# A change to a kernel

A Trainium2 kernel in Tile for eight cores. Each change is traced through the code before it is run; then its result is given, and at the end why.

## The reference

~~~python
import numpy as np
import jax
import jax.numpy as jnp
def _softmax(x, axis=-1):
    return jax.nn.softmax(x, axis=axis)
def _gelu(x):
    return jax.nn.gelu(x, approximate=True)
def _silu(x):
    return jax.nn.silu(x)
def _sigmoid(x):
    return jax.nn.sigmoid(x)
def _layernorm(x, axis=-1, eps=1e-05):
    m = jnp.mean(x, axis=axis, keepdims=True)
    v = jnp.var(x, axis=axis, keepdims=True)
    return (x - m) / jnp.sqrt(v + eps)
def _scatter_add(tgt, idx, src, axis=0):
    return tgt.at[idx].add(src)
def _segment_sum(src, seg, n):
    return jax.ops.segment_sum(src, seg, n)
kernel_name = 'mk_seq_preln_d1_jaxref_r8_8ba3ef'
def setup_float32(seed: int=0):
    np.random.seed(seed)
    _w = jnp.asarray
    def _L0_attn_setup():
        import jax, jax.numpy as jnp
        import numpy as np
        B, S, IN_DIM, D_MODEL, NUM_HEADS = (4, 256, 128, 128, 16)
        HEAD_DIM = D_MODEL // NUM_HEADS
        CAUSAL = True
        NEG = -9000000000000000.0
        def _xavier(key, shape):
            fan_out, fan_in = shape
            limit = (6.0 / (fan_in + fan_out)) ** 0.5
            return jax.random.uniform(key, shape, jnp.float32, -limit, limit)
        key = jax.random.key(0)
        ks = jax.random.split(key, 5)
        x = jax.random.normal(ks[0], (B, S, IN_DIM), jnp.float32)
        Wq = _xavier(ks[1], (D_MODEL, IN_DIM))
        Wk = _xavier(ks[2], (D_MODEL, IN_DIM))
        Wv = _xavier(ks[3], (D_MODEL, IN_DIM))
        Wo = _xavier(ks[4], (D_MODEL, D_MODEL))
        bq = jnp.zeros((D_MODEL,), jnp.float32)
        bk = jnp.zeros((D_MODEL,), jnp.float32)
        bv = jnp.zeros((D_MODEL,), jnp.float32)
        bo = jnp.zeros((D_MODEL,), jnp.float32)
        return {'x': x, 'Wq': Wq, 'bq': bq, 'Wk': Wk, 'bk': bk, 'Wv': Wv, 'bv': bv, 'Wo': Wo, 'bo': bo}
    _L0_attn_in = _L0_attn_setup()
    def _L0_ffn_setup():
        import jax, jax.numpy as jnp
        import numpy as np
        D_MODEL, FF_DIM = (128, 256)
        N_SHARED, N_ROUTED, TOP_K = (1, 8, 2)
        BATCH, SEQ = (2, 256)
        key = jax.random.key(0)
        ks = jax.random.split(key, 8)
        init = lambda k, shape: jax.random.normal(k, shape, jnp.float32) * 0.02
        x = jax.random.normal(ks[0], (BATCH, SEQ, D_MODEL), jnp.float32)
        Wg = init(ks[1], (D_MODEL, N_ROUTED))
        Ws1 = init(ks[2], (D_MODEL, FF_DIM))
        Ws3 = init(ks[3], (D_MODEL, FF_DIM))
        Ws2 = init(ks[4], (FF_DIM, D_MODEL))
        We1 = init(ks[5], (N_ROUTED, D_MODEL, FF_DIM))
        We3 = init(ks[6], (N_ROUTED, D_MODEL, FF_DIM))
        We2 = init(ks[7], (N_ROUTED, FF_DIM, D_MODEL))
        return {'x': x, 'Wg': Wg, 'Ws1': Ws1, 'Ws3': Ws3, 'Ws2': Ws2, 'We1': We1, 'We3': We3, 'We2': We2}
    _L0_ffn_in = _L0_ffn_setup()
    _d = {'L0_attn_x': _L0_attn_in['x'], 'L0_attn_Wq': _L0_attn_in['Wq'], 'L0_attn_bq': _L0_attn_in['bq'], 'L0_attn_Wk': _L0_attn_in['Wk'], 'L0_attn_bk': _L0_attn_in['bk'], 'L0_attn_Wv': _L0_attn_in['Wv'], 'L0_attn_bv': _L0_attn_in['bv'], 'L0_attn_Wo': _L0_attn_in['Wo'], 'L0_attn_bo': _L0_attn_in['bo'], 'L0_ffn_Wg': _L0_ffn_in['Wg'], 'L0_ffn_Ws1': _L0_ffn_in['Ws1'], 'L0_ffn_Ws3': _L0_ffn_in['Ws3'], 'L0_ffn_Ws2': _L0_ffn_in['Ws2'], 'L0_ffn_We1': _L0_ffn_in['We1'], 'L0_ffn_We3': _L0_ffn_in['We3'], 'L0_ffn_We2': _L0_ffn_in['We2']}
    _x0 = _d['L0_attn_x']
    _d['L0_attn_x'] = jax.random.normal(jax.random.fold_in(jax.random.key(0), 1), (4, 1024, 128), dtype=_x0.dtype)
    del _x0
    return _d
def reference_float32(L0_attn_x, L0_attn_Wq, L0_attn_bq, L0_attn_Wk, L0_attn_bk, L0_attn_Wv, L0_attn_bv, L0_attn_Wo, L0_attn_bo, L0_ffn_Wg, L0_ffn_Ws1, L0_ffn_Ws3, L0_ffn_Ws2, L0_ffn_We1, L0_ffn_We3, L0_ffn_We2):
    def _L0_attn_ref(x, Wq, bq, Wk, bk, Wv, bv, Wo, bo):
        import jax, jax.numpy as jnp
        import numpy as np
        B, S, IN_DIM, D_MODEL, NUM_HEADS = (4, 256, 128, 128, 16)
        HEAD_DIM = D_MODEL // NUM_HEADS
        CAUSAL = True
        NEG = -9000000000000000.0
        def _xavier(key, shape):
            fan_out, fan_in = shape
            limit = (6.0 / (fan_in + fan_out)) ** 0.5
            return jax.random.uniform(key, shape, jnp.float32, -limit, limit)
        batch, seq, _ = x.shape
        q = x @ Wq.T + bq
        k = x @ Wk.T + bk
        v = x @ Wv.T + bv
        def split(t):
            return t.reshape(batch, seq, NUM_HEADS, HEAD_DIM).transpose(0, 2, 1, 3)
        q, k, v = (split(q), split(k), split(v))
        scores = jnp.einsum('bhqd,bhkd->bhqk', q, k) / jnp.sqrt(jnp.float32(HEAD_DIM))
        if CAUSAL:
            mask = jnp.tril(jnp.ones((seq, seq), bool))
            scores = jnp.where(mask, scores, jnp.float32(NEG))
        attn = jax.nn.softmax(scores, axis=-1)
        out = jnp.einsum('bhqk,bhkd->bhqd', attn, v)
        out = out.transpose(0, 2, 1, 3).reshape(batch, seq, D_MODEL)
        return out @ Wo.T + bo
    def _L0_ffn_ref(x, Wg, Ws1, Ws3, Ws2, We1, We3, We2):
        import jax, jax.numpy as jnp
        import numpy as np
        D_MODEL, FF_DIM = (128, 256)
        N_SHARED, N_ROUTED, TOP_K = (1, 8, 2)
        BATCH, SEQ = (2, 256)
        B, S, d = x.shape
        E = Wg.shape[1]
        xf = x.reshape(-1, d)
        T = xf.shape[0]
        gates = jax.nn.sigmoid(xf @ Wg)
        vals, idx = jax.lax.top_k(gates, TOP_K)
        vals = vals / vals.sum(axis=-1, keepdims=True)
        w = jnp.zeros((T, E), x.dtype).at[jnp.arange(T)[:, None], idx].add(vals)
        shared = jax.nn.silu(xf @ Ws1) * (xf @ Ws3) @ Ws2
        h = jax.nn.silu(jnp.einsum('td,edf->tef', xf, We1)) * jnp.einsum('td,edf->tef', xf, We3)
        routed = jnp.einsum('tef,efd,te->td', h, We2, w)
        out = (shared + routed) / (N_SHARED + TOP_K)
        return out.reshape(B, S, d)
    x = L0_attn_x
    x = x + _L0_attn_ref(_layernorm(x, axis=-1), L0_attn_Wq, L0_attn_bq, L0_attn_Wk, L0_attn_bk, L0_attn_Wv, L0_attn_bv, L0_attn_Wo, L0_attn_bo)
    x = x + _L0_ffn_ref(_layernorm(x, axis=-1), L0_ffn_Wg, L0_ffn_Ws1, L0_ffn_Ws3, L0_ffn_Ws2, L0_ffn_We1, L0_ffn_We3, L0_ffn_We2)
    return x
_drawn_inputs = setup_float32
def setup_float32(seed=0):
    import zlib
    import numpy as np
    out = dict(_drawn_inputs(seed))
    spreads = {'L0_attn_bq': (0.0, 0.664),
     'L0_attn_bk': (0.0, 0.8),
     'L0_attn_bv': (0.0, 0.1),
     'L0_attn_bo': (0.0, 0.1)}
    factors = {'L0_ffn_Wg': 8.0,
     'L0_ffn_Ws1': 8.0,
     'L0_ffn_Ws3': 8.0,
     'L0_ffn_Ws2': 8.0,
     'L0_ffn_We1': 8.0,
     'L0_ffn_We3': 8.0,
     'L0_ffn_We2': 8.0}
    for name, (base, spread) in spreads.items():
        noise = np.random.default_rng([zlib.crc32(name.encode()), seed]).standard_normal(out[name].shape)
        drawn = base * np.exp(spread * noise) if base else spread * noise
        out[name] = jnp.asarray(drawn.astype(out[name].dtype))
    for name, factor in factors.items():
        out[name] = (out[name] * factor).astype(out[name].dtype)
    return out
def setup_inputs():
    return {k: jnp.asarray(v).astype(jnp.bfloat16) for k, v in setup_float32(0).items()}
def reference(**inputs):
    out = reference_float32(**{k: v.astype(jnp.float32) for k, v in inputs.items()})
    return jax.tree.map(lambda v: v.astype(jnp.bfloat16), out)
~~~

## The kernel

This version passes the check below.

~~~python
from contextlib import ExitStack
import ml_dtypes
import numpy as np
from concourse import bass, mybir
BF = mybir.dt.bfloat16
FH = mybir.dt.float16
F32 = mybir.dt.float32
ACT = mybir.ActivationFunctionType
ALU = mybir.AluOpType
ENG = mybir.EngineType
EPS = 1e-5
H, NS = 16, 4
MASKED = -60000.0
SCALE = 1.0 / float(np.sqrt(8.0))
def input_shard_spec():
    return {"L0_attn_x": (("core_a", "core_b"), None, None)}
def kernel(tc, ins, outs):
    nc = tc.nc
    out = outs[0]
    x = ins["L0_attn_x"]
    par = nc.gpsimd.partition_id() & 1
    par_pe = {}
    k = np.arange(128)[:, None]
    i = np.arange(64)[None, :]
    masks = np.stack([np.where(k <= 2 * i + p, 0.0, MASKED) for p in range(2)], 0).astype(np.float16)
    mask_d = nc.inline_tensor(masks, name="causal_masks")
    hm = np.zeros((128, H, 128), np.float16)
    for h in range(H):
        hm[8 * h : 8 * h + 8, h, :] = 1.0
    hm_d = nc.inline_tensor(hm, name="head_masks")
    eyes = np.stack([np.eye(128, dtype=ml_dtypes.bfloat16).view(np.float16), np.eye(128, dtype=np.float16)], 1)
    id_d = nc.inline_tensor(eyes, name="idents_bf_fh")
    sel = np.zeros((128, 8, 128), np.float16)
    for e in range(8):
        sel[e, e, :] = 1.0
    sel_d = nc.inline_tensor(sel, name="expert_sel")
    with ExitStack() as st:
        cp = st.enter_context(tc.sbuf_pool(name="const", bufs=1))
        wk = st.enter_context(tc.sbuf_pool(name="work", bufs=2))
        pp = st.enter_context(tc.sbuf_pool(name="probs", bufs=8))
        sm = st.enter_context(tc.sbuf_pool(name="small", bufs=4))
        psS = st.enter_context(tc.psum_pool(name="psS", bufs=3))
        psA = st.enter_context(tc.psum_pool(name="psA", bufs=1))
        tl = st.enter_context(tc.sbuf_pool(name="tail", bufs=8))
        x4 = st.enter_context(tc.sbuf_pool(name="x2", bufs=NS))
        x_sb = cp.tile([128, 8, 128], BF, name="x_sb")
        xv = x[0].rearrange("(s p) d -> p s d", p=128)
        idents = cp.tile([128, 2, 128], FH, name="idents")
        ident, idh = idents[:, 0, :].bitcast(BF), idents[:, 1, :]
        wraw = cp.tile([128, 4, 128], BF, name="wraw")
        bqk = cp.tile([128, 2], BF, name="bqk")
        hmask = cp.tile([128, H, 128], FH, name="hmask")
        bvo = cp.tile([128, 2, 128], BF, name="bvo")
        cmask = cp.tile([128, 64], FH, name="cmask")
        xq = cp.tile([128, NS, 128], BF, name="xq")
        wg = cp.tile([128, 8], BF, name="wg")
        esel = cp.tile([128, 8, 128], FH, name="esel")
        wgtw = [cp.tile([128, 128], FH, name=f"wgtw{j}") for j in range(NS)]
        w1 = cp.tile([128, 9, 256], BF, name="w1")
        w3 = cp.tile([128, 9, 256], BF, name="w3")
        w2 = cp.tile([128, 9, 2, 128], BF, name="w2")
        def attn_in(nm):
            return ins["L0_attn_" + nm]
        def ffn_in(nm):
            return ins["L0_ffn_" + nm]
        nc.sync.dma_start(out=x_sb[:, 0:2, :], in_=xv[:, 0:2, :])
        nc.scalar.dma_start(out=idents[:], in_=id_d[:, :, :])
        nc.sync.dma_start(out=wraw[:, 0, :], in_=attn_in("Wq")[:, :])
        nc.scalar.dma_start(out=wraw[:, 1, :], in_=attn_in("Wk")[:, :])
        nc.sync.dma_start(out=bqk[:, 0:1], in_=attn_in("bq")[:, None])
        nc.sync.dma_start(out=bqk[:, 1:2], in_=attn_in("bk")[:, None])
        nc.sync.dma_start(out=hmask[:, 0:8, :], in_=hm_d[:, 0:8, :])
        nc.gpsimd.dma_start(out=cmask[:], in_=mask_d[bass.ds(par, 1), :, :].rearrange("o k i -> (o k) i"))
        nc.sync.dma_start(out=x_sb[:, 2:4, :], in_=xv[:, 2:4, :])
        nc.sync.dma_start(out=wraw[:, 2, :], in_=attn_in("Wv")[:, :])
        nc.sync.dma_start(out=bvo[:, 0, :], in_=attn_in("bv")[None, :].to_broadcast([128, 128]))
        nc.sync.dma_start(out=hmask[:, 8:16, :], in_=hm_d[:, 8:16, :])
        nc.sync.dma_start(out=x_sb[:, 4:8, :], in_=xv[:, 4:8, :])
        nc.sync.dma_start(out=wraw[:, 3, :], in_=attn_in("Wo")[:, :])
        nc.sync.dma_start(out=bvo[:, 1, :], in_=attn_in("bo")[None, :].to_broadcast([128, 128]))
        nc.gpsimd.dma_start(
            out=xq[:], in_=x[0].rearrange("(j p t) d -> p j t d", p=128, t=2)[:, :, bass.ds(par, 1), :].rearrange("p j t d -> p j (t d)")
        )
        nc.sync.dma_start(out=wg[:], in_=ffn_in("Wg")[:, :])
        nc.sync.dma_start(out=esel[:], in_=sel_d[:, :, :])
        nc.sync.dma_start(out=w1[:, 8, :], in_=ffn_in("Ws1")[:, :])
        nc.sync.dma_start(out=w3[:, 8, :], in_=ffn_in("Ws3")[:, :])
        nc.sync.dma_start(out=w2[:, 8], in_=ffn_in("Ws2").rearrange("(c f) d -> f c d", f=128))
        nc.sync.dma_start(out=w1[:, 0:8, :], in_=ffn_in("We1").rearrange("e d f -> d e f"))
        nc.sync.dma_start(out=w3[:, 0:8, :], in_=ffn_in("We3").rearrange("e d f -> d e f"))
        for c in range(2):
            nc.sync.dma_start(out=w2[:, 0:8, c, :], in_=ffn_in("We2").rearrange("e (c f) d -> c f e d", f=128)[c])
        euler = cp.tile([128, 8], F32, name="euler")
        nhalf = cp.tile([128, 8], F32, name="nhalf")
        vaug = cp.tile([128, 8, H, 9], BF, name="vaug")
        bqkf = cp.tile([128, 2], F32, name="bqkf")
        idf = cp.tile([128, 128], F32, name="idf")
        wT = cp.tile([128, 3, 128], BF, name="wT")
        woT = cp.tile([128, 128], F32, name="woT")
        epst = cp.tile([128, 1], F32, name="epst")
        xn = cp.tile([128, 8, 128], FH, name="xn")
        xT = cp.tile([128, 8, 128], FH, name="xT")
        kT = cp.tile([128, 8, 128], FH, name="kT")
        qm = [cp.tile([128, H, 128], FH, name=f"qm{j}") for j in range(NS)]
        mv = cp.tile([128, 8, 2], F32, name="mv")
        rstd = cp.tile([128, 8], F32, name="rstd")
        xb = cp.tile([128, NS, 128], F32, name="xb")
        osb = [cp.tile([128, 128], BF, name=f"osb{j}") for j in range(NS)]
        every = [cp.tile([128, 8, 128], BF, name=f"every{j}") for j in range(NS)]
        xTq = xT[:].rearrange("p s t -> p (s t)").rearrange("p (j i t) -> p j i t", j=NS, t=2)
        sched = ExitStack()
        sched.enter_context(tc.manual_schedule(engines={ENG.PE, ENG.Activation, ENG.DVE, ENG.Pool}))
        qs = {}
        def bn(src, mvt):
            stt = sm.tile([128, 6], F32, name="bnst")
            nc.vector.bn_stats(stt[:], src)
            nc.vector.bn_aggr(mvt, stt[:])
        sts = {}
        def p_stats1(j):
            sts[j] = sm.tile([128, 2, 6], F32, name="bnst2")
            for n in range(2):
                nc.vector.bn_stats(sts[j][:, n, :], x_sb[:, 2 * j + n, :])
        def p_stats2(j):
            for n in range(2):
                nc.vector.bn_aggr(mv[:, 2 * j + n, :], sts[j][:, n, :])
        def p_stats(j):
            p_stats1(j)
            p_stats2(j)
        def p_rstd_pool(j):
            sl = slice(2 * j, 2 * j + 2)
            ve = sm.tile([128, 2], F32, name="ve")
            nc.vector.tensor_scalar_add(ve[:], mv[:, sl, 1], EPS)
            nc.gpsimd.tensor_tensor(rstd[:, sl], ve[:], nhalf[:, 0:2], ALU.pow)
        def p_xn(j, eng):
            for s in (2 * j, 2 * j + 1):
                eng.tensor_scalar(xn[:, s, :], x_sb[:, s, :], mv[:, s, 0:1], rstd[:, s : s + 1], ALU.subtract, ALU.mult)
        def p_slot():
            return psS.tile([128, 2, 512], F32, tag="S", name="pro")
        def p_xT_mm(j, slot=None):
            pt = (slot or p_slot())[:, 0, 0:128].bitcast(FH).rearrange("p (s t) -> p s t", s=2)
            for s in (2 * j, 2 * j + 1):
                nc.tensor.transpose(pt[:, s - 2 * j, :], xn[:, s, :], idh)
            return pt
        def p_xT_cp(j, pt):
            nc.vector.tensor_copy(xT[:, 2 * j : 2 * j + 2, :], pt)
        def p_qk_mm(j, slot=None):
            pk = (slot or p_slot())[:, 0, :]
            nc.tensor.matmul(pk[:, 0:128], wT[:, 0, :], xTq[:, j, :, bass.ds(par_pe[0], 1)], start=True, stop=True)
            nc.tensor.matmul(pk[:, 256:512], wT[:, 1, :], xT[:, 2 * j : 2 * j + 2, :], start=True, stop=True)
            return pk
        def p_qk_cp(j, pk):
            q = wk.tile([128, 128], FH, name="q")
            qs[j] = q
            nc.vector.tensor_scalar_add(q[:], pk[:, 0:128], bqkf[:, 0:1])
            kp = pk[:, 256:512].rearrange("p (s t) -> p s t", s=2)
            kt = kT[:, 2 * j : 2 * j + 2, :]
            if j < 2:
                nc.scalar.activation(kt, kp, ACT.Identity, bias=bqkf[:, 1:2])
            else:
                nc.vector.tensor_scalar_add(kt, kp, bqkf[:, 1:2])
        def p_qm(j, eng, h0, n):
            eng.tensor_tensor(qm[j][:, h0 : h0 + n, :], qs[j][:].unsqueeze(1).to_broadcast([128, n, 128]), hmask[:, h0 : h0 + n, :], ALU.mult)
        def p_v_mm(j, slot=None):
            pv_ = (slot or p_slot())[:, 1, 0:256].rearrange("p (s t) -> p s t", s=2)
            for s in (2 * j, 2 * j + 1):
                nc.tensor.matmul(pv_[:, s - 2 * j, :], xT[:, s, :], wT[:, 2, :], start=True, stop=True)
            return pv_
        def p_v_cp(j, pv_):
            for s in (2 * j, 2 * j + 1):
                nc.vector.tensor_tensor(
                    vaug[:, s, :, 0:8],
                    pv_[:, s - 2 * j, :].rearrange("p (h d) -> p h d", h=H),
                    bvo[:, 0, :].rearrange("p (h d) -> p h d", h=H),
                    ALU.add,
                )
        def p_wT_mm(n, slot=None):
            pw = (slot or p_slot())[:, 0, 256:320].bitcast(BF)
            nc.tensor.transpose(pw, wraw[:, n, :], ident)
            return pw
        def p_wT_cp(n, pw):
            nc.vector.tensor_copy(woT[:] if n == 3 else wT[:, n, :], pw)
        units = []
        for j in range(NS):
            order = [2 * j, 2 * j + 1] + list(range(2 * j))
            for kb in order:
                if kb == 2 * j + 1:
                    units.append((j, kb, list(range(16)), 64))
                else:
                    units.append((j, kb, list(range(8)), 0))
                    units.append((j, kb, list(range(8, 16)), 0))
        n_u = len(units)
        s_tiles, p_tiles, pv_t = {}, {}, {}
        last_of = {j: max(u for u in range(n_u) if units[u][0] == j) for j in range(NS)}
        pv_left = {j: sum(len(un[2]) for un in units if un[0] == j) for j in range(NS)}
        pv_first = {j: True for j in range(NS)}
        def e_qk(u):
            j, kb, heads, c0 = units[u]
            n = len(heads)
            s = psS.tile([128, 1024], F32, tag="S", name="S")
            s_tiles[u] = s
            for g in range(2):
                hs = heads[g * n // 2 : (g + 1) * n // 2]
                m = kb >= 2 * j
                nc.tensor.matmul(
                    s[:, 512 * g : 512 * (g + 1)], kT[:, kb, :], qm[j][:, hs[0] : hs[-1] + 1, c0:128], start=True, stop=not m
                )
                if m:
                    sv = s[:, 512 * g : 512 * (g + 1)].rearrange("p (h q) -> p h q", h=n // 2)[:, :, 0:64]
                    nc.tensor.matmul(sv, idh, cmask[:].unsqueeze(1).to_broadcast([128, n // 2, 64]), start=False, stop=True)
        def e_exp(u):
            j, kb, heads, c0 = units[u]
            n, w = len(heads), 128 - c0
            p = pp.tile([128, n, w], BF, tag="P", name="P")
            p_tiles[u] = p
            nc.scalar.activation(p[:], s_tiles.pop(u)[:].rearrange("p (h q) -> p h q", h=n), ACT.Exp, scale=SCALE)
        def e_pv(u):
            j, kb, heads, c0 = units[u]
            if j not in pv_t:
                pv_t[j] = psA.tile([128, H, 9], F32, tag="pv", name="pv")
            p = p_tiles.pop(u)
            for a, h in enumerate(heads):
                pv_left[j] -= 1
                nc.tensor.matmul(
                    pv_t[j][c0:128, h, :], p[:, a, :], vaug[:, kb, h, :], start=pv_first[j], stop=pv_left[j] == 0, skip_group_check=True
                )
                pv_first[j] = False
        x1s, x2Ts, ys = {}, {}, {}
        def misc(shape, dt, name, j=0):
            return psA.tile(shape, dt, tag="pv" if j == NS - 1 else "misc", name=name)
        attn = {}
        def normalise(j):
            pv = pv_t[j]
            rl = sm.tile([128, H], F32, name="rl")
            a = wk.tile([128, H, 8], F32, name="a")
            attn[j] = a
            return [
                lambda: nc.vector.reciprocal(rl[:], pv[:, :, 8]),
                lambda: nc.vector.tensor_tensor(a[:], pv[:, :, 0:8], rl[:].unsqueeze(2).to_broadcast([128, H, 8]), ALU.mult),
            ]
        def g_post(j):
            a = attn[j]
            yield []
            pt = misc([128, 128], F32, "pat", j)
            nc.tensor.transpose(pt[:], a[:].rearrange("p h d -> p (h d)"), idf[:])
            yield None
            aT = wk.tile([128, 128], F32, name="aT")
            yield [lambda: nc.vector.tensor_copy(aT[:], pt[:])]
            po = misc([128, 128], F32, "po", j)
            nc.tensor.matmul(po[:], aT[:], woT[:], start=True, stop=True)
            yield None
            x1 = tl.tile([128, 128], F32, tag="x1", name="x1")
            x1s[j] = x1
            mv2 = sm.tile([128, 2], F32, name="mv2")
            stt = sm.tile([128, 6], F32, name="bnst")
            ve = sm.tile([128, 1], F32, name="ve2")
            yield [
                lambda: nc.vector.tensor_tensor(x1[:], po[:], xb[:, j, :], ALU.add),
                lambda: nc.vector.bn_stats(stt[:], x1[:]),
                lambda: nc.vector.bn_aggr(mv2[:], stt[:]),
                lambda: nc.vector.tensor_scalar_add(ve[:], mv2[:, 1:2], EPS),
            ]
            r2 = sm.tile([128, 1], F32, name="r2")
            nc.gpsimd.tensor_tensor(r2[:], ve[:], nhalf[:, 0:1], ALU.pow)
            yield None
            xn2 = wk.tile([128, 128], FH, name="xn2")
            x2T = x4.tile([128, 9, 128], FH, tag="x2T", name="x2T")
            x2Ts[j] = x2T
            yield [lambda: nc.vector.tensor_scalar(xn2[:], x1[:], mv2[:, 0:1], r2[:], ALU.subtract, ALU.mult)]
            pt2 = misc([128, 128], FH, "pt2", j)
            nc.tensor.transpose(pt2[:], xn2[:], idh)
            yield None
            yield [lambda: nc.vector.tensor_copy(x2T[:, 8, :], pt2[:])]
            pg = misc([128, 8], F32, "pg", j)
            pgs[j] = pg
            nc.tensor.matmul(pg[:], x2T[:, 8, :], wg[:], start=True, stop=True)
            yield None
        pgs = {}
        def topk(ex, j):
            g1 = sm.tile([128, 8], F32, name="g1")
            g = sm.tile([128, 8], F32, name="g")
            m8 = sm.tile([128, 8], F32, name="m8")
            den = sm.tile([128, 1], F32, name="den")
            rest = sm.tile([128, 8], F32, name="rest")
            rden = sm.tile([128, 1], F32, name="rden")
            seln = sm.tile([128, 8], F32, name="seln")
            wgt = wgtw[j][:, 0:8]
            return wgt, [
                lambda: nc.vector.tensor_scalar_add(g1[:], ex[:], 1.0),
                lambda: nc.vector.reciprocal(g[:], g1[:]),
                lambda: nc.vector.max(m8[:], g[:]),
                lambda: nc.vector.memset(m8[:, 2:8], -1.0),
                lambda: nc.vector.tensor_tensor(den[:], m8[:, 0:1], m8[:, 1:2], ALU.add),
                lambda: nc.vector.match_replace(rest[:], m8[:], g[:], 0.0),
                lambda: nc.vector.reciprocal(rden[:], den[:]),
                lambda: nc.vector.tensor_tensor(seln[:], g[:], rest[:], ALU.subtract),
                lambda: nc.vector.tensor_scalar(wgt, seln[:], rden[:], None, ALU.mult),
            ]
        def g_route(j):
            lg = sm.tile([128, 8], F32, name="lg")
            yield [lambda: nc.vector.tensor_scalar(lg[:], pgs[j][:], -1.0, None, ALU.mult)]
            ex = sm.tile([128, 8], F32, name="ex")
            nc.gpsimd.tensor_tensor(ex[:], euler[:], lg[:], ALU.pow)
            yield None
            yield []
            yield None
            wgt, ops = topk(ex, j)
            yield ops
            pwt = misc([128, 128], FH, "pwt", j)
            nc.tensor.transpose(pwt[:], wgtw[j][:], idh)
            yield None
            wgT = sm.tile([128, 128], FH, name="wgT")
            yield [lambda: nc.vector.tensor_copy(wgT[:], pwt[:])]
            x2T = x2Ts[j]
            for c in range(2):
                pb = misc([128, 4, 128], F32, "pb", j)
                for e in range(4):
                    nc.tensor.matmul(pb[:, e, :], esel[:, 4 * c + e, :], wgT[:], start=True, stop=True)
                yield None
                yield [
                    lambda pb=pb, c=c: nc.vector.tensor_tensor(
                        x2T[:, 4 * c : 4 * c + 4, :], pb[:], x2T[:, 8, :].unsqueeze(1).to_broadcast([128, 4, 128]), ALU.mult
                    )
                ]
            yield None
        def mm_h(o, j, e):
            for f in range(2):
                nc.tensor.matmul(o[:, f, :], w1[:, e, 128 * f : 128 * f + 128], x2Ts[j][:, 8, :], start=True, stop=True)
        def mm_g(o, j, e):
            for f in range(2):
                nc.tensor.matmul(o[:, f, :], w3[:, e, 128 * f : 128 * f + 128], x2Ts[j][:, e, :], start=True, stop=True)
        def mm_y(j, b, e, first, last):
            for f in range(2):
                nc.tensor.matmul(ys[j][:], b[:, f, :], w2[:, e, f, :], start=first and f == 0, stop=last and f == 1)
        prods = {}
        def wide_h(s, j, es):
            for n, e in enumerate(es):
                mm_h(s[:, n], j, e)
        def wide_g(s, j, es):
            for n, e in enumerate(es):
                mm_g(s[:, n], j, e)
        def wide_silu(h, es):
            a = tl.tile([128, len(es), 2, 128], BF, tag="tsilu", name="tsilu")
            nc.scalar.activation(a[:], h[:, 0 : len(es)], ACT.Silu)
            return a
        def wide_prod(a, g, j, es, k):
            b = tl.tile([128, len(es), 2, 128], BF, tag="tprod", name="tprod")
            nc.vector.scalar_tensor_tensor(b[:], a[:], k, g[:, 0 : len(es)], ALU.mult, ALU.mult)
            for n, e in enumerate(es):
                prods[j, e] = b[:, n]
        JOBS = ((8,), (0, 1), (2, 3), (4, 5), (6, 7))
        def phase2():
            jobs = [(j, es) for j in range(NS) for es in JOBS]
            last = [g_slot_post(NS - 1)]
            def e_y(j, es):
                if es == JOBS[0]:
                    ys[j] = psA.tile([128, 128], F32, tag="misc", name="y")
                for e in es:
                    mm_y(j, prods[j, e], e, e == 8, e == 7)
                if es == JOBS[-1]:
                    nc.vector.scalar_tensor_tensor(osb[j][:], ys[j][:], 1.0 / 3.0, x1s[j][:], ALU.mult, ALU.add)
                    send(j)
            for op in normalise(NS - 1):
                op()
            while posts or last:
                for q, name in ((last, "last"), (posts, "posts")):
                    for op in pe_phase(name, q):
                        op()
            for j, es in jobs:
                s = psS.tile([128, 2, 2, 2, 128], F32, tag="S", name="hgw")
                wide_h(s[:, 0], j, es)
                wide_g(s[:, 1], j, es)
                a = wide_silu(s[:, 0], es)
                wide_prod(a, s[:, 1], j, es, 1.0)
                e_y(j, es)
        ov = out.rearrange("b (j p t) d -> j p b t d", j=NS, t=2)
        def send(j):
            inc = cc.remote_dma_broadcast_einops(every[j][:], osb[j][:], remote_sem=cc.sems[j], repeat="R p f -> S p R f")
            cc.wait_inc(cc.sems[j], inc, acquire=[every[j][:]])
            nc.sync.dma_start(out=ov[j], in_=every[j][:].rearrange("p (b t) d -> p b t d", t=2))
        cc = st.enter_context(tc.collective(replica_groups=[list(range(8))], shared_outs=[e[:] for e in every], sems=NS))
        warm = cp.tile([128, 512], FH, name="warm")
        nc.vector.memset(warm[:], 0.0)
        nc.vector.memset(epst[:], EPS)
        nc.gpsimd.memset(nhalf[:], -0.5)
        nc.gpsimd.memset(euler[:], float(np.e))
        for j in range(NS):
            nc.vector.memset(wgtw[j][:], 0.0)
        nc.gpsimd.tensor_copy(bqkf[:], bqk[:])
        wps = psA.tile([128, 512], F32, tag="misc", name="wps")
        def warm_up(n, w=512):
            for _ in range(n):
                nc.tensor.matmul(wps[:, 0:w], warm[:, 0:128], warm[:, 0:w], start=True, stop=True)
        warm_up(4)
        par_pe[0] = nc.tensor.partition_id() & 1
        warm_up(1)
        p_stats(0)
        sd = sm.tile([128, 2], F32, name="sd")
        nc.scalar.activation(sd[:], mv[:, 0:2, 1], ACT.Sqrt, bias=epst[:])
        nc.vector.reciprocal(rstd[:, 0:2], sd[:])
        pw = psS.tile([128, 2, 128], BF, tag="S", name="pwqk")
        for n in range(2):
            nc.tensor.transpose(pw[:, n, :], wraw[:, n, :], ident)
            warm_up(3, 128)
        nc.scalar.copy(wT[:, 0:2, :], pw[:])
        nc.scalar.preload_act_table(ACT.Exp)
        p_xn(0, nc.vector)
        pt = p_xT_mm(0)
        warm_up(4, 128)
        p_xT_cp(0, pt)
        p_stats1(1)
        pk = p_qk_mm(0)
        warm_up(4)
        p_qk_cp(0, pk)
        p_stats2(1)
        p_qm(0, nc.vector, 0, 4)
        p_qm(0, nc.vector, 4, 4)
        p_rstd_pool(1)
        nc.gpsimd.memset(vaug[:, :, :, 8:9], 1.0)
        nc.gpsimd.tensor_copy(idf[:], ident)
        e_qk(0)
        p_qm(0, nc.vector, 8, 8)
        e_qk(1)
        p_xn(1, nc.vector)
        pt = p_xT_mm(1)
        e_qk(2)
        p_xT_cp(1, pt)
        pk = p_qk_mm(1)
        pw = p_wT_mm(2)
        e_exp(0)
        e_exp(1)
        p_qk_cp(1, pk)
        p_qm(1, nc.vector, 0, 4)
        p_qm(1, nc.vector, 4, 4)
        e_qk(3)
        p_wT_cp(2, pw)
        p_qm(1, nc.vector, 8, 8)
        pvp = p_v_mm(0)
        e_qk(4)
        p_stats(2)
        p_rstd_pool(2)
        p_v_cp(0, pvp)
        p_xn(2, nc.vector)
        def g_prologue():
            yield []
            yield None
            yield []
            slot = p_slot()
            pt2 = p_xT_mm(2, slot)
            pw = p_wT_mm(3, slot)
            pvp1 = p_v_mm(1, slot)
            yield None
            nc.gpsimd.tensor_tensor(xb[:], xq[:], bvo[:, 1, :].unsqueeze(1).to_broadcast([128, NS, 128]), ALU.add)
            yield [lambda: p_xT_cp(2, pt2), lambda: p_wT_cp(3, pw), lambda: p_v_cp(1, pvp1)]
            slot = p_slot()
            pk2 = p_qk_mm(2, slot)
            pvp2 = p_v_mm(2, slot)
            yield None
            yield [lambda: p_qk_cp(2, pk2)] + [lambda g=g: p_qm(2, nc.gpsimd, g, 4) for g in range(0, H, 4)] + [
                lambda: p_v_cp(2, pvp2),
                lambda: p_stats(3),
                lambda: p_rstd_pool(3),
            ]
            yield None
            yield [lambda: p_xn(3, nc.vector)]
            pt3 = p_xT_mm(3)
            yield None
            yield [lambda: p_xT_cp(3, pt3)]
            slot = p_slot()
            pk3 = p_qk_mm(3, slot)
            pvp3 = p_v_mm(3, slot)
            yield None
            yield [lambda: p_qk_cp(3, pk3), lambda: p_v_cp(3, pvp3)]
            for g in range(0, H, 4):
                p_qm(3, nc.gpsimd, g, 4)
                yield None
                yield []
            yield None
        def g_slot_post(j):
            yield from g_post(j)
            yield from g_route(j)
        def resume(queue):
            while queue:
                r = next(queue[0], "end")
                if r != "end":
                    return r
                queue.pop(0)
            return None
        def weave(streams):
            streams = [list(x) for x in streams if x]
            while streams:
                for x in streams:
                    x.pop(0)()
                streams = [x for x in streams if x]
        pros, posts = [g_prologue()], []
        pend_pv, fin = [], []
        state = {"pros": "dve", "posts": "dve", "last": "dve"}
        def pe_phase(name, queue):
            if state[name] == "pe" and queue:
                resume(queue)
                state[name] = "dve"
                return []
            if queue:
                r = resume(queue)
                if queue:
                    state[name] = "pe"
                return r or []
            return []
        for u in range(n_u):
            if u > 1:
                e_exp(u)
            if 5 <= u + 2 < n_u:
                e_qk(u + 2)
            streams = [normalise(j) for j in fin]
            posts.extend(g_slot_post(j) for j in fin)
            fin = []
            post_ops = pe_phase("posts", posts)
            if state["posts"] == "dve" and posts:
                post_ops = pe_phase("posts", posts)
            weave([pe_phase("pros", pros)])
            weave([[f for x in streams for f in x]])
            weave([post_ops])
            fresh = any(w >= 0 and units[w][0] != units[u][0] for w in (u - 1, u - 2))
            pend_pv.append((u + (3 if fresh else 2 if u < 8 else 1), u))
            for dl, v in sorted(pend_pv):
                if dl <= u:
                    e_pv(v)
                    pend_pv.remove((dl, v))
                    if pv_left[units[v][0]] == 0 and units[v][0] < NS - 1:
                        fin.append(units[v][0])
        nc.scalar.preload_act_table_set("silu_and_others")
        for dl, v in sorted(pend_pv):
            e_pv(v)
        sched.close()
        phase2()
~~~

## The check

Each version is built for the chip and then run in the instruction-level simulator with its race detector on. The run must end, and the outputs must be finite and agree with the reference within bounds. A version can fail by a data race, a semaphore race, a deadlock, NaN or inf, wrong values, a read of memory that it has not written, or a refusal by the build. The simulator fills memory that was never written with NaN and refuses most reads of bytes that still belong to an earlier tile. Tile gives a tile its slot at its first write; tiles of one tag take their slots in the order in which the code first writes them, while other ready work may be reordered; a deadlock over slots is found when the kernel is built.

## Change 1, to the kernel above

~~~diff
--- before.py
+++ after.py
@@ -30,10 +30,6 @@
     hm_d = nc.inline_tensor(hm, name="head_masks")
     eyes = np.stack([np.eye(128, dtype=ml_dtypes.bfloat16).view(np.float16), np.eye(128, dtype=np.float16)], 1)
     id_d = nc.inline_tensor(eyes, name="idents_bf_fh")
-    sel = np.zeros((128, 8, 128), np.float16)
-    for e in range(8):
-        sel[e, e, :] = 1.0
-    sel_d = nc.inline_tensor(sel, name="expert_sel")
     with ExitStack() as st:
         cp = st.enter_context(tc.sbuf_pool(name="const", bufs=1))
         wk = st.enter_context(tc.sbuf_pool(name="work", bufs=2))
@@ -54,8 +50,6 @@
         cmask = cp.tile([128, 64], FH, name="cmask")
         xq = cp.tile([128, NS, 128], BF, name="xq")
         wg = cp.tile([128, 8], BF, name="wg")
-        esel = cp.tile([128, 8, 128], FH, name="esel")
-        wgtw = [cp.tile([128, 128], FH, name=f"wgtw{j}") for j in range(NS)]
         w1 = cp.tile([128, 9, 256], BF, name="w1")
         w3 = cp.tile([128, 9, 256], BF, name="w3")
         w2 = cp.tile([128, 9, 2, 128], BF, name="w2")
@@ -82,7 +76,6 @@
             out=xq[:], in_=x[0].rearrange("(j p t) d -> p j t d", p=128, t=2)[:, :, bass.ds(par, 1), :].rearrange("p j t d -> p j (t d)")
         )
         nc.sync.dma_start(out=wg[:], in_=ffn_in("Wg")[:, :])
-        nc.sync.dma_start(out=esel[:], in_=sel_d[:, :, :])
         nc.sync.dma_start(out=w1[:, 8, :], in_=ffn_in("Ws1")[:, :])
         nc.sync.dma_start(out=w3[:, 8, :], in_=ffn_in("Ws3")[:, :])
         nc.sync.dma_start(out=w2[:, 8], in_=ffn_in("Ws2").rearrange("(c f) d -> f c d", f=128))
@@ -90,8 +83,9 @@
         nc.sync.dma_start(out=w3[:, 0:8, :], in_=ffn_in("We3").rearrange("e d f -> d e f"))
         for c in range(2):
             nc.sync.dma_start(out=w2[:, 0:8, c, :], in_=ffn_in("We2").rearrange("e (c f) d -> c f e d", f=128)[c])
+        nhalf = cp.tile([128, 8], F32, name="nhalf")
         euler = cp.tile([128, 8], F32, name="euler")
-        nhalf = cp.tile([128, 8], F32, name="nhalf")
+        aall = cp.tile([128, NS, H, 8], F32, name="aall")
         vaug = cp.tile([128, 8, H, 9], BF, name="vaug")
         bqkf = cp.tile([128, 2], F32, name="bqkf")
         idf = cp.tile([128, 128], F32, name="idf")
@@ -109,7 +103,7 @@
         every = [cp.tile([128, 8, 128], BF, name=f"every{j}") for j in range(NS)]
         xTq = xT[:].rearrange("p s t -> p (s t)").rearrange("p (j i t) -> p j i t", j=NS, t=2)
         sched = ExitStack()
-        sched.enter_context(tc.manual_schedule(engines={ENG.PE, ENG.Activation, ENG.DVE, ENG.Pool}))
+        sched.enter_context(tc.manual_schedule(engines={ENG.Activation, ENG.DVE}))
         qs = {}
         def bn(src, mvt):
             stt = sm.tile([128, 6], F32, name="bnst")
@@ -225,102 +219,118 @@
                 )
                 pv_first[j] = False
         x1s, x2Ts, ys = {}, {}, {}
-        def misc(shape, dt, name, j=0):
-            return psA.tile(shape, dt, tag="pv" if j == NS - 1 else "misc", name=name)
-        attn = {}
         def normalise(j):
             pv = pv_t[j]
             rl = sm.tile([128, H], F32, name="rl")
-            a = wk.tile([128, H, 8], F32, name="a")
-            attn[j] = a
             return [
                 lambda: nc.vector.reciprocal(rl[:], pv[:, :, 8]),
-                lambda: nc.vector.tensor_tensor(a[:], pv[:, :, 0:8], rl[:].unsqueeze(2).to_broadcast([128, H, 8]), ALU.mult),
+                lambda: nc.vector.tensor_tensor(aall[:, j], pv[:, :, 0:8], rl[:].unsqueeze(2).to_broadcast([128, H, 8]), ALU.mult),
             ]
-        def g_post(j):
-            a = attn[j]
+        gates = {}
+        def e_gate(key):
+            pg, ex = gates.pop(key)
+            nc.scalar.activation(ex[:], pg[:], ACT.Exp, scale=-1.0)
+        def g_slot_post(js, tag, last):
+            n, j0 = len(js), js[0]
+            def bank(shape, dt, name):
+                return psA.tile(shape, dt, tag=tag, name=name)
+            def small(shape, name):
+                return sm.tile(shape, F32, name=name + str(n))
             yield []
-            pt = misc([128, 128], F32, "pat", j)
-            nc.tensor.transpose(pt[:], a[:].rearrange("p h d -> p (h d)"), idf[:])
-            yield None
-            aT = wk.tile([128, 128], F32, name="aT")
+            pt = bank([128, n, 128], F32, "pat")
+            for i in range(n):
+                nc.tensor.transpose(pt[:, i, :], aall[:, j0 + i].rearrange("p h d -> p (h d)"), idf[:])
+            yield None
+            aT = wk.tile([128, n, 128], F32, name=f"aT{n}")
             yield [lambda: nc.vector.tensor_copy(aT[:], pt[:])]
-            po = misc([128, 128], F32, "po", j)
-            nc.tensor.matmul(po[:], aT[:], woT[:], start=True, stop=True)
-            yield None
-            x1 = tl.tile([128, 128], F32, tag="x1", name="x1")
-            x1s[j] = x1
-            mv2 = sm.tile([128, 2], F32, name="mv2")
-            stt = sm.tile([128, 6], F32, name="bnst")
-            ve = sm.tile([128, 1], F32, name="ve2")
+            po = bank([128, n, 128], F32, "po")
+            for i in range(n):
+                nc.tensor.matmul(po[:, i, :], aT[:, i, :], woT[:], start=True, stop=True)
+            yield None
+            x1 = tl.tile([128, n, 128], F32, name=f"x1_{n}")
+            mv2 = small([128, n, 2], "mv2")
+            stt = small([128, n, 6], "bnst")
+            ve = small([128, n], "ve2")
+            for i in range(n):
+                x1s[j0 + i] = x1[:, i, :]
+            yield (
+                [lambda: nc.vector.tensor_tensor(x1[:], po[:], xb[:, j0 : j0 + n, :], ALU.add)]
+                + [lambda i=i: nc.vector.bn_stats(stt[:, i, :], x1[:, i, :]) for i in range(n)]
+                + [lambda i=i: nc.vector.bn_aggr(mv2[:, i, :], stt[:, i, :]) for i in range(n)]
+                + [lambda: nc.vector.tensor_scalar_add(ve[:], mv2[:, :, 1], EPS)]
+            )
+            r2 = small([128, n], "r2")
+            nc.gpsimd.tensor_tensor(r2[:], ve[:], nhalf[:, 0:n], ALU.pow)
+            yield None
+            xn2 = wk.tile([128, n, 128], FH, name=f"xn2_{n}")
             yield [
-                lambda: nc.vector.tensor_tensor(x1[:], po[:], xb[:, j, :], ALU.add),
-                lambda: nc.vector.bn_stats(stt[:], x1[:]),
-                lambda: nc.vector.bn_aggr(mv2[:], stt[:]),
-                lambda: nc.vector.tensor_scalar_add(ve[:], mv2[:, 1:2], EPS),
+                lambda i=i: nc.vector.tensor_scalar(
+                    xn2[:, i, :], x1[:, i, :], mv2[:, i, 0:1], r2[:, i : i + 1], ALU.subtract, ALU.mult
+                )
+                for i in range(n)
             ]
-            r2 = sm.tile([128, 1], F32, name="r2")
-            nc.gpsimd.tensor_tensor(r2[:], ve[:], nhalf[:, 0:1], ALU.pow)
-            yield None
-            xn2 = wk.tile([128, 128], FH, name="xn2")
-            x2T = x4.tile([128, 9, 128], FH, tag="x2T", name="x2T")
-            x2Ts[j] = x2T
-            yield [lambda: nc.vector.tensor_scalar(xn2[:], x1[:], mv2[:, 0:1], r2[:], ALU.subtract, ALU.mult)]
-            pt2 = misc([128, 128], FH, "pt2", j)
-            nc.tensor.transpose(pt2[:], xn2[:], idh)
-            yield None
-            yield [lambda: nc.vector.tensor_copy(x2T[:, 8, :], pt2[:])]
-            pg = misc([128, 8], F32, "pg", j)
-            pgs[j] = pg
-            nc.tensor.matmul(pg[:], x2T[:, 8, :], wg[:], start=True, stop=True)
-            yield None
-        pgs = {}
-        def topk(ex, j):
-            g1 = sm.tile([128, 8], F32, name="g1")
-            g = sm.tile([128, 8], F32, name="g")
-            m8 = sm.tile([128, 8], F32, name="m8")
-            den = sm.tile([128, 1], F32, name="den")
-            rest = sm.tile([128, 8], F32, name="rest")
-            rden = sm.tile([128, 1], F32, name="rden")
-            seln = sm.tile([128, 8], F32, name="seln")
-            wgt = wgtw[j][:, 0:8]
-            return wgt, [
-                lambda: nc.vector.tensor_scalar_add(g1[:], ex[:], 1.0),
-                lambda: nc.vector.reciprocal(g[:], g1[:]),
-                lambda: nc.vector.max(m8[:], g[:]),
-                lambda: nc.vector.memset(m8[:, 2:8], -1.0),
-                lambda: nc.vector.tensor_tensor(den[:], m8[:, 0:1], m8[:, 1:2], ALU.add),
-                lambda: nc.vector.match_replace(rest[:], m8[:], g[:], 0.0),
+            pt2 = bank([128, n, 128], FH, "pt2")
+            for i in range(n):
+                nc.tensor.transpose(pt2[:, i, :], xn2[:, i, :], idh)
+            yield None
+            x2T = x4.tile([128, n, 9, 128], FH, name=f"x2T{n}")
+            for i in range(n):
+                x2Ts[j0 + i] = x2T[:, i]
+            yield [lambda: nc.vector.tensor_copy(x2T[:, :, 8, :], pt2[:])]
+            pg = bank([128, n, 8], F32, "pg")
+            for i in range(n):
+                nc.tensor.matmul(pg[:, i, :], x2T[:, i, 8, :], wg[:], start=True, stop=True)
+            yield None
+            ex = small([128, n, 8], "ex")
+            m8 = small([128, n, 8], "m8")
+            rest = small([128, n, 8], "rest")
+            g = small([128, n, 8], "g")
+            keep = small([128, n, 8], "keep")
+            wu = small([128, n, 8], "wu")
+            den = small([128, n], "den")
+            rden = small([128, n], "rden")
+            wgt = small([128, n, 8], "wgt")
+            lg = small([128, n, 8], "lg")
+            first = [lambda: nc.vector.tensor_copy(lg[:], pg[:])]
+            if last:
+                first.append(lambda: nc.gpsimd.tensor_tensor(ex[:, 0], euler[:], lg[:, 0], ALU.pow))
+            else:
+                gates[tag] = (lg, ex)
+            first += [lambda i=i: nc.vector.max(m8[:, i, :], lg[:, i, :]) for i in range(n)]
+            first += [lambda: nc.vector.memset(m8[:, :, 2:8], 3.0e38)]
+            first += [lambda i=i: nc.vector.match_replace(rest[:, i, :], m8[:, i, :], lg[:, i, :], -3.0e38) for i in range(n)]
+            first += [lambda: nc.vector.tensor_tensor(keep[:], lg[:], rest[:], ALU.is_gt)]
+            yield first
+            yield None
+            ops = [
+                lambda: nc.vector.tensor_scalar_add(ex[:], ex[:], 1.0),
+                lambda: nc.vector.reciprocal(g[:], ex[:]),
+                lambda: nc.vector.tensor_tensor(wu[:], g[:], keep[:], ALU.mult),
+                lambda: nc.vector.tensor_reduce(den[:], wu[:], mybir.AxisListType.X, ALU.add),
                 lambda: nc.vector.reciprocal(rden[:], den[:]),
-                lambda: nc.vector.tensor_tensor(seln[:], g[:], rest[:], ALU.subtract),
-                lambda: nc.vector.tensor_scalar(wgt, seln[:], rden[:], None, ALU.mult),
+                lambda: nc.vector.tensor_tensor(wgt[:], wu[:], rden[:].unsqueeze(2).to_broadcast([128, n, 8]), ALU.mult),
             ]
-        def g_route(j):
-            lg = sm.tile([128, 8], F32, name="lg")
-            yield [lambda: nc.vector.tensor_scalar(lg[:], pgs[j][:], -1.0, None, ALU.mult)]
-            ex = sm.tile([128, 8], F32, name="ex")
-            nc.gpsimd.tensor_tensor(ex[:], euler[:], lg[:], ALU.pow)
-            yield None
-            yield []
-            yield None
-            wgt, ops = topk(ex, j)
-            yield ops
-            pwt = misc([128, 128], FH, "pwt", j)
-            nc.tensor.transpose(pwt[:], wgtw[j][:], idh)
-            yield None
-            wgT = sm.tile([128, 128], FH, name="wgT")
-            yield [lambda: nc.vector.tensor_copy(wgT[:], pwt[:])]
-            x2T = x2Ts[j]
-            for c in range(2):
-                pb = misc([128, 4, 128], F32, "pb", j)
-                for e in range(4):
-                    nc.tensor.matmul(pb[:, e, :], esel[:, 4 * c + e, :], wgT[:], start=True, stop=True)
+            eng = nc.vector if last else nc.gpsimd
+            xs = [wk.tile([128, 8, 128], FH, name=f"xs{i}") for i in range(n)]
+            def scaled(i, c):
+                es = slice(4 * c, 4 * c + 4)
+                eng.tensor_tensor(
+                    xs[i][:, es, :],
+                    xn2[:, i, :].unsqueeze(1).to_broadcast([128, 4, 128]),
+                    wgt[:, i, es].unsqueeze(2).to_broadcast([128, 4, 128]),
+                    ALU.mult,
+                )
+            yield ops + [lambda i=i, c=c: scaled(i, c) for i in range(n) for c in range(2)]
+            for i in range(n):
+                pt3 = bank([128, 8, 128], FH, "pt3")
+                for e in range(8):
+                    nc.tensor.transpose(pt3[:, e, :], xs[i][:, e, :], idh)
                 yield None
-                yield [
-                    lambda pb=pb, c=c: nc.vector.tensor_tensor(
-                        x2T[:, 4 * c : 4 * c + 4, :], pb[:], x2T[:, 8, :].unsqueeze(1).to_broadcast([128, 4, 128]), ALU.mult
-                    )
+                cps = [
+                    lambda i=i, pt3=pt3, c=c: nc.vector.tensor_copy(x2T[:, i, 4 * c : 4 * c + 4, :], pt3[:, 4 * c : 4 * c + 4, :])
+                    for c in range(2)
                 ]
+                yield cps
             yield None
         def mm_h(o, j, e):
             for f in range(2):
@@ -350,21 +360,26 @@
         JOBS = ((8,), (0, 1), (2, 3), (4, 5), (6, 7))
         def phase2():
             jobs = [(j, es) for j in range(NS) for es in JOBS]
-            last = [g_slot_post(NS - 1)]
             def e_y(j, es):
                 if es == JOBS[0]:
                     ys[j] = psA.tile([128, 128], F32, tag="misc", name="y")
                 for e in es:
                     mm_y(j, prods[j, e], e, e == 8, e == 7)
                 if es == JOBS[-1]:
-                    nc.vector.scalar_tensor_tensor(osb[j][:], ys[j][:], 1.0 / 3.0, x1s[j][:], ALU.mult, ALU.add)
+                    nc.vector.scalar_tensor_tensor(osb[j][:], ys[j][:], 1.0 / 3.0, x1s[j], ALU.mult, ALU.add)
                     send(j)
             for op in normalise(NS - 1):
                 op()
-            while posts or last:
-                for q, name in ((last, "last"), (posts, "posts")):
-                    for op in pe_phase(name, q):
-                        op()
+            for queue, phase in (([g_slot_post([NS - 1], "pv", True)], "dve"), (posts, state["posts"])):
+                while queue:
+                    if phase == "pe":
+                        resume(queue)
+                        for key in list(gates):
+                            e_gate(key)
+                    else:
+                        for op in resume(queue) or ():
+                            op()
+                    phase = "dve" if phase == "pe" else "pe"
             for j, es in jobs:
                 s = psS.tile([128, 2, 2, 2, 128], F32, tag="S", name="hgw")
                 wide_h(s[:, 0], j, es)
@@ -383,8 +398,6 @@
         nc.vector.memset(epst[:], EPS)
         nc.gpsimd.memset(nhalf[:], -0.5)
         nc.gpsimd.memset(euler[:], float(np.e))
-        for j in range(NS):
-            nc.vector.memset(wgtw[j][:], 0.0)
         nc.gpsimd.tensor_copy(bqkf[:], bqk[:])
         wps = psA.tile([128, 512], F32, tag="misc", name="wps")
         def warm_up(n, w=512):
@@ -475,9 +488,6 @@
                 yield None
                 yield []
             yield None
-        def g_slot_post(j):
-            yield from g_post(j)
-            yield from g_route(j)
         def resume(queue):
             while queue:
                 r = next(queue[0], "end")
@@ -493,7 +503,7 @@
                 streams = [x for x in streams if x]
         pros, posts = [g_prologue()], []
         pend_pv, fin = [], []
-        state = {"pros": "dve", "posts": "dve", "last": "dve"}
+        state = {"pros": "dve", "posts": "dve"}
         def pe_phase(name, queue):
             if state[name] == "pe" and queue:
                 resume(queue)
@@ -508,10 +518,13 @@
         for u in range(n_u):
             if u > 1:
                 e_exp(u)
+            for key in list(gates):
+                e_gate(key)
             if 5 <= u + 2 < n_u:
                 e_qk(u + 2)
             streams = [normalise(j) for j in fin]
-            posts.extend(g_slot_post(j) for j in fin)
+            if NS - 2 in fin:
+                posts.append(g_slot_post(list(range(NS - 1)), "misc", False))
             fin = []
             post_ops = pe_phase("posts", posts)
             if state["posts"] == "dve" and posts:
~~~

### Trace

1. Hunks, in order.
 - `sel`, `esel`, their DMA and `wgtw` with its memsets go.
 - `nhalf` and `euler` swap places; `aall` [128,4,16,8] F32 is added (2048 bytes a partition).
 - `manual_schedule` keeps only Activation and DVE.
 - `normalise` writes `aall[:, j]` instead of `a`.
 - `g_post`, `topk` and `g_route` merge into `g_slot_post(js, tag, last)`, with PSUM tags "misc" or "pv" and sizes by n = 3 or 1.
 - `gates`/`e_gate` move Exp to ScalarE for the batched slots.
 - `phase2` drains two queues itself; `x1s[j]` is now an access pattern.
 - The main loop calls `e_gate` and queues one post for slots 0 to 2.

2. Are removed names still used? `esel`, `wgtw`, `misc`, `attn`, `pgs` and `topk` had all their readers in the deleted blocks. `x1s[j]` loses its `[:]` in `e_y`, matching its new form `x1[:, i, :]`. `x2Ts[j]` is `x2T[:, i]`, shape [128,9,128], so `x2Ts[j][:, 8, :]` still selects a block of 128 tokens. Closed.

3. PSUM sizes. `psS` holds 3 slots of 4096 bytes, six banks; `psA` has "pv" and "misc", two banks; total eight. The new tiles in `psA`: [128,3,128] F32 is 1536 bytes, `pt3` [128,8,128] FH is exactly 2048, `pg` is 96. Each fits one bank. The FH transposes write even runs of 128 elements, which the Trainium skill's PSUM page gives as landing at their own addresses. They accumulate nothing, so each one's clearing of bits costs nothing.

4. SBUF. Constants are near 65 KiB. `wk`: (256+1536+512+768+256+3·2048)·2, about 19 KB. `pp` 16 KiB, `tl` 4096·8 = 32 KiB, `x4` (6912+2304)·4 = 36 KiB, `sm` some 10 KiB. About 180 KB against 208 KiB: clear by a wide margin.

5. Unit counts. Slot j has 3+4j units: 3, 7, 11, 15, so `n_u` = 36. Slot 2 ends at u = 20; its deadline is 21, so `fin` holds 2 after u = 21, and at u = 22 `normalise(2)` is emitted and the post is appended. `normalise(0)` and `normalise(1)` were emitted earlier, so all of `aall[:, 0:3]` has writers before the transposes. At u = 22 the first dve phase yields `[]`. u = 23: "pat" transposes, then the `aT` copy. u = 24: `po`, then `x1` and statistics. u = 25: `r2`, `xn2`. u = 26: `pt2`, then block 8 of `x2T`. u = 27: `pg`, then `first`. u = 28: `e_gate` at the top, then `ops` and the `scaled` calls. u = 29, 30, 31: `pt3` for i = 0, 1, 2 with copies. u = 32 ends it. `posts` is empty before `phase2`.

6. Can `e_gate` read `lg` before its writer, or run after `ops`? `gates[tag]` is set when `first` is yielded at u = 27, and `weave([post_ops])` emits the `lg` copy in that same trip. `e_gate` comes at the start of u = 28, before `scalar_add(ex...)` in that trip. `ex` is written whole by the Exp. Both ends are in order.

7. Slots. "misc" carries `wps`, then pat, po, pt2, pg, three `pt3`, then the `y` tiles; each is last read by a DVE op emitted before the next one's first write. "pv" carries the four `pv` tiles, then the last slot's tiles, and `normalise(NS - 1)` is emitted ahead of them. Does `pg` in "misc" outlive its copy? Its sole reader is the `lg` copy, since `e_gate` receives `lg`. `xs0` is used twice with two bufs. No cycle is visible: for "misc" and "pv" the code order itself satisfies the waits.

8. PE and Pool leave the manual schedule. May a PV matmul with `start=False` move ahead of the one with `start=True` in the same bank? They name disjoint columns, and a clear arriving late would lose sums. Tile tracks dependencies by bank and tensor, leaving TensorE pairs in queue order. The printed code does not show the scheduler's treatment of that pair, so this remains a small risk without a shown failure. Data between engines still receives semaphores.

9. New operands. GpSimd's `scaled` takes `xn2` and `wgt`, both SBUF, output `xs` in SBUF. The `pow` with `lg[:, 0]` is SBUF only. VectorE `max` and `match_replace` read `lg` in SBUF. `tensor_reduce` goes along the free axis. Nothing touches PSUM from Pool.

10. Selection. `lg` is the plain logit. `max` gives descending values, entries 2 to 7 become 3.0e38, which match nothing, and the two largest become -3.0e38 in `rest`. `keep` is 1 there and 0 elsewhere, where `lg` equals `rest`. Sigmoid is monotone, so the same experts are picked.

11. Gate values, batched path. `nc.scalar.activation(ex[:], pg[:], ACT.Exp, scale=-1.0)` on `lg` gives exp(-l); adding 1 and taking the reciprocal gives sigmoid(l). Right for slots 0 to 2.

12. Gate values, last slot. Before, `lg` was `pgs[j] * -1.0`, and `ex` was euler^lg = exp(-l). Now `first = [lambda: nc.vector.tensor_copy(lg[:], pg[:])]` keeps the sign, and the last branch issues `nc.gpsimd.tensor_tensor(ex[:, 0], euler[:], lg[:, 0], ALU.pow)`. Could `euler` hold 1/e? `nc.gpsimd.memset(euler[:], float(np.e))` is untouched, so no. `ex` = exp(+l), and `g` = 1/(1+exp(l)) = sigmoid(-l).

13. Size of it. `Wg` has spread 0.16 over 128 normalised inputs, so logits spread about 1.8. With top logits 2.6 and 1.5 the right gates are 0.93 and 0.82, weights 0.53 and 0.47. The kernel gets 0.07 and 0.18, weights 0.28 and 0.72. The denominator stays positive, so all is finite. The routed part has order one after the division by 3 with weights enlarged eightfold, so shifts of tenths hit the last quarter of tokens on every core. bfloat16 rounding does not explain that away.

14. Scaled transposes: `xs` = `xn2` times the expert weight, transposed to block e, read by `mm_g` only. That is equivalent to the former `pb` product.

15. Weighing. Step 12 is certain on every schedule and finite. The reordering of step 8 is only possible and would also tend to wrong values. No wait, slot or space fault stands before it. The forecast is wrong values in slot 3.

Verdict before the run: it gives wrong values (chance of passing: 4 in 100).

### Result

The version gave wrong values.

~~~text
AssertionError: relative error 1.421124e-01 > 2e-2
assert 0.1421124406288221 < 0.02
~~~

## Trying a fix

Step 12 found this fault: the last slot's gates become sigmoid(-l). The message's relative error 1.421124e-01 against 2e-2, with no NaN, suits step 13's finite shift in a quarter of the tokens. Since `lg` must stay unnegated for the selection, the base `euler`, read only there, should hold 1/e.

~~~diff
--- before.py
+++ after.py
@@ -398,5 +398,5 @@
         nc.vector.memset(epst[:], EPS)
         nc.gpsimd.memset(nhalf[:], -0.5)
-        nc.gpsimd.memset(euler[:], float(np.e))
+        nc.gpsimd.memset(euler[:], float(np.exp(-1.0)))
         nc.gpsimd.tensor_copy(bqkf[:], bqk[:])
         wps = psA.tile([128, 512], F32, tag="misc", name="wps")
~~~

With base 1/e the `pow` gives exp(-l), so the last slot's `g` is sigmoid(l), as in the batched slots, whose Exp does not read `euler`. `max` and `match_replace` still see plain logits. No space, slot or dependency changes. What remains is the order of the PV matmuls of step 8, or another value fault behind the first error; both look unlikely. Chance of passing: 90 in 100.

The patched version passed the check.

The run confirms that the base was the fault: with 1/e in `euler` the values agree in the simulator; the patched version was not run on a chip. The patch cures the fault in one line and gives up neither an overlap nor a part of the change. Negating `lg` in a separate tile for the `pow` would be another place to mend. The name `euler` no longer fits its content.

## Why change 1 failed

The rule is plain algebra from the code: the minus sign of exp(-l) must sit in the exponent or in the base, exactly once. Before the change, `tensor_scalar(lg[:], pgs[j][:], -1.0, None, ALU.mult)` had put it in the exponent, so base e was right. A chip would compute the same wrong gates, since no timing enters (not run).

The trace in hindsight. The forecast of wrong values was right. Step 12 decided it, by setting the copy that does not negate beside the unchanged `euler` base; step 11 showed why the other three slots are sound.

Step 7 is false in "each is last read by a DVE op": `wps` in tag "misc" is never read, only written by warm-up matmuls. Step 13's "weights 0.28 and 0.72" come from rounded gates; logits 2.6 and 1.5 give 0.27 and 0.73. Its "order one" for the routed part is an estimate.

Step 8's "They name disjoint columns" holds only for heads other than 0: the `start=True` matmul writes head 0, and later key blocks accumulate into the same head 0 columns. Step 8 also rested on scheduler behaviour that is not printed. The patched version has the same reduced `manual_schedule`, so that doubt did not fail the check in the simulator; it settles nothing about the chip. The slot, space and operand doubts of steps 3, 4, 7 and 9 did not fail it either.

To carry over. When a rewrite moves a negation between a logit, an activation's `scale` and the base of a `pow`, work out the exponent's sign on every branch separately, including the one that serves only the last slot.
